# A change to a kernel

A Trainium2 kernel in raw Bass for eight cores. Each change is traced through the code before it is run; then its result is given, and at the end why.

## The inputs

From the reference program:

~~~python
kernel_name = 'mk_hybrid_d1_jaxref_r8_25d5ce'
~~~

The reference program's inputs, by name, type and shape, before any split over the cores:

~~~text
L0_attn_a_x: float32 [2, 1024, 128]
L0_attn_a_w_qkv: float32 [8, 16, 48]
L0_attn_a_w_proj: float32 [8, 16, 16]
L0_attn_a_b_proj: float32 [128]
L0_attn_b_ln1_g: float32 [128]
L0_attn_b_ln1_b: float32 [128]
L0_attn_b_w_qkv: float32 [128, 384]
L0_attn_b_b_qkv: float32 [384]
L0_attn_b_w_out: float32 [128, 128]
L0_attn_b_b_out: float32 [128]
L0_attn_b_ln2_g: float32 [128]
L0_attn_b_ln2_b: float32 [128]
L0_attn_b_w1: float32 [128, 512]
L0_attn_b_b1: float32 [512]
L0_attn_b_w2: float32 [512, 128]
L0_attn_b_b2: float32 [128]
L0_ffn_router_w: float32 [8, 128]
L0_ffn_w1: float32 [8, 512, 128]
L0_ffn_b1: float32 [8, 512]
L0_ffn_w2: float32 [8, 128, 512]
L0_ffn_b2: float32 [8, 128]
~~~

## The kernel

This version passes the check below. Parts that the changes do not touch are left out, as marked.

~~~python
from contextlib import ExitStack
import numpy as np
import concourse.bass as bass
from concourse import mybir
F32 = mybir.dt.float32
F32R = mybir.dt.float32r
BF16 = mybir.dt.bfloat16
ALU = mybir.AluOpType
ACT = mybir.ActivationFunctionType
AX = mybir.AxisListType.X
P = 128
B, N, CORES = 2, 1024, 8
OWN = B * N // CORES
BK = 64
TQ = OWN + BK
NT = N // P
H, D = 16, 8
SCALE = float(D) ** -0.5
EPS = 1e-5
PAIRS, QUADS = H // 2, H // 4
E, FF = 8, 512
FC = FF // P
WINDOWS = OWN // BK
GROUPS, ROWS = 4, 32
ONES_HI, ONES_LO = 3 * D, 3 * D + 1
KT2 = NT // 2
OWN_AT = BK
COLS0 = ((0, OWN_AT, P), (1, OWN_AT + P, P), (2, 0, BK))
COLS1 = ((0, 0, P), (1, P, P))
FIRST = dict(ident=P, wk=P, wq=P, rows1=1, maskg=GROUPS, hmask=2, pad=1)
SECOND = dict(wv=P)
LATER = dict(wpa=P, bpa=P, rw=E, b1e=E * FC, colb=12, maskh=H, hm=2,
             wqkvb=3 * P, bvb=P, bob=P, b2b=P, wob=P, w1b=FF, w2b=FC * P)
# ... lines 34 to 80 stand in the diff
    return sum(x[0] == "max" for x in SLOTTED[:SLOTTED.index(("max", p, c)) + 1])
def offsets(sizes):
    at, found = 0, {}
    for name, n in sizes.items():
# ... lines 85 to 87 left out
def build(nc, dram, out):
    with ExitStack() as ctx:
        def sb(name, shape, dt=F32, stack=ctx):
            return stack.enter_context(nc.sbuf_tensor(name, shape, dt))
        sems = {}
        def S(name):
            if name not in sems:
                sems[name] = ctx.enter_context(nc.semaphore(name))
            return sems[name]
# ... lines 97 to 104 left out
        ident, wk, wq, rows1, maskg, hmask = (c1[k] for k in ("ident", "wk", "wq", "rows1", "maskg", "hmask"))
        wv = c4["wv"]
# ... lines 107 to 114 left out
        X = sb("X", [P, NT, P])
        XN = sb("XN", [P, NT, P])
        HN = sb("HN", [P, 3, P])
        rs = sb("rs", [P, 3, H])
        st = sb("st", [P, NT, 6])
        mv = sb("mv", [P, NT, 2])
        rstd = sb("rstd", [P, NT])
        rstd2 = sb("rstd2", [P, 3])
        mhalf = sb("mhalf", [P, NT])
# ... lines 124 to 127 left out
        warmth = sb("warmth", [P, 512], BF16)
        XT = sb("XT", [P, N])
        WR = [sb(f"WR{j}", [P, 2, FF]) for j in range(2)]
        WH = sb("WH", [P, E, 2, FF], F32R)
# ... lines 132 to 153 stand in the diff
            XH = sb("XH", [P, TQ], F32R, two)
            XL = sb("XL", [P, TQ], F32R, two)
            CB = sb("CB", [P, E, TQ], F32, two)
            L = sb("L", [P, 3, E], F32, two)
            beats = sb("beats", [P, 3, E, E], BF16, two)
            ties = sb("ties", [P, 3, E, E], BF16, two)
            rank = sb("rank", [P, 3, E], F32, two)
            lmax = sb("lmax", [P, 3], F32, two)
            apart = sb("apart", [P, 3], F32, two)
            ratios = sb("ratios", [P, 3], F32, two)
            comb = sb("comb", [P, 3, E], F32, two)
            cres = sb("cres", [P, 3, E], F32, two)
            combT = sb("combT", [E, TQ], F32, two)
            yw = [sb(f"yw{j}", [P, TQ], F32, two) for j in range(2)]
            acc = sb("acc", [P, TQ], F32, two)
            with ExitStack() as hidden:
                G = [sb(f"G{j}", [P, FC, TQ], F32, hidden) for j in range(2)]
                GH = [sb(f"GH{j}", [P, FC, TQ], F32R, hidden) for j in range(2)]
                GL = [sb(f"GL{j}", [P, FC, TQ], F32R, hidden) for j in range(2)]
            QF = sb("QF", [P, OWN], F32, two)
            QM = sb("QM", [P, WINDOWS, H, BK], F32, two)
            KT = sb("KT", [P, TQ], F32, two)
            Vb = sb("Vb", [P, WINDOWS, H, 32], F32, two)
            PB = [sb(f"PB{j}", [P, 4, P], F32, two) for j in range(4)]
            PT = [sb(f"PT{j}", [P, 4, P], F32, two) for j in range(4)]
            mxb = sb("mxb", [P, 4, PAIRS // 2], F32, two)
            OTb = sb("OTb", [P, 2, QUADS, P], F32, two)
# ... lines 181 to 187 stand in the diff
        block = ctx.enter_context(nc.Block())
        LATE_TURNS = 2 * WINDOWS - 2
        WITH_HALO, ALONE = ((0, P), (1, P), (2, BK)), ((0, P), (1, P))
        NORM_TILES = dict(na=tuple((t, P) for t in range(NT)), n0=WITH_HALO, nb=WITH_HALO,
# ... lines 192 to 203 left out
        def norm_apply(ve, tag, x, dst, i, rstd_count):
            t, n = NORM_TILES[tag][i]
            ve.wait_ge(S("norm_rstd"), rstd_count)
            nc.vector.tensor_scalar(dst[0:n, t, :], x[0:n, t, :], mv[0:n, t, 0:1], rstd[0:n, t:t + 1],
                                    ALU.subtract, ALU.mult).then_inc(S(f"{tag}_normed"), 1)
# ... lines 209 to 215 left out
        def copy_sums(act, tag, dst, done):
            for i, (t, n) in enumerate(NORM_TILES[tag]):
                act.wait_ge(S("norm_stats"), norm_at[tag] + i + 1)
                nc.scalar.activation(dst[0:n, t, :], sums(tag)(t, n), ACT.Copy).then_inc(S(done), 1)
        RSTD_AT = dict(na=0, n0=2, nb=3, nb2=5, n1=6)
        def norm_vector(ve, tag, x, dst, ready, copied):
# ... lines 222 to 228 left out
            for i in range(len(tiles)):
                ve.wait_ge(S(copied), i + 1)
                norm_apply(ve, tag, x, dst, i, RSTD_AT[tag] + 1)
        def norm_guard(ve, lo, hi, moments, to, scale, eps):
            ve.wait_ge(S("norm_moments"), moments)
            nc.vector.tensor_scalar(to[:, lo:hi], mv[:, lo:hi, 1], scale, eps, ALU.mult, ALU.add).then_inc(S("norm_guarded"), 1)
# ... lines 235 to 237 left out
        def keep_warm(n, bank=5):
            for _ in range(n):
                nc.tensor.matmul(ps[:, bank, :], warmth[:, 0:P], warmth[:, :], start=True, stop=True)
        def turn(pe, src, cols, bank, normed):
            for i, (t, at, n) in enumerate(cols):
                pe.wait_ge(S(normed), i + 1)
                last = nc.tensor.transpose(ps[:, bank, at:at + n], src[0:n, t, :], ident[0:n, 0:n])
# ... lines 245 to 249 left out
        class Mixture:
# ... lines 251 to 258 left out
            def tensor(self, pe):
                n, e0 = self.n, self.e0
                def up(e):
                    for f in range(FC):
# ... lines 263 to 265 left out
                        for k, (a, x) in enumerate(((WH, XH), (WL, XH), (WH, XL))):
                            if e == 0 and f == 0 and k == 2:
                                pe.wait_ge(self.sem("xl"), 1)
                            ins = nc.tensor.matmul(ps[:, UB[f], 0:n], a[:, e, 0, w], x[:, 0:n],
                                                   start=(k == 0), stop=(k == 2))
                        ins.then_inc(S("up_done"), 1)
                        if (e, f) == COMBINE_AT:
                            pe.wait_ge(self.sem("weights"), 1)
                            for t, at, k in self.cols:
                                last = nc.tensor.transpose(ps[0:E, TB, at:at + k], comb[0:k, t, :], ident[0:k, 0:k])
                            last.then_inc(self.sem("combT_full"), 1)
                def down(e):
# ... lines 278 to 285 left out
                    for half in range(2):
# ... lines 287 to 301 left out
                        for f in chunks:
                            ins = product(f, WH, GL, 2)
                    ins.then_inc(S("down_done"), 1)
                pe.wait_ge(S(self.residual), len(self.cols))
                for t, at, k in self.cols:
                    last = nc.tensor.transpose(ps[:, YB[0], at:at + k], X[0:k, t, :], ident[0:k, 0:k])
                last.then_inc(S("residual_turned"), 1)
                keep_warm(*self.warm)
                for i, (t, at, k) in enumerate(self.cols):
                    pe.wait_ge(S(self.normed), i + 1)
                    for bank in (CBB, TB):
                        last = nc.tensor.transpose(ps[:, bank, at:at + k], XN[0:k, t, :], ident[0:k, 0:k])
# ... lines 314 to 316 left out
                for t, at, k in self.cols:
                    last = nc.tensor.matmul(ps[0:k, CBB, t * E:(t + 1) * E], XT[:, at:at + k], rw, start=True, stop=True)
# ... lines 319 to 333 left out
                for t, at, k in self.cols:
                    nc.tensor.matmul(sums("nb")(t, k), yw[(E - 1) % 2][:, at:at + k], ident, start=False, stop=True,
                                     skip_group_check=True).then_inc(self.sem("y_turned"), 1)
# ... lines 337 to 411 left out
            def route(self, ve, first_half, second_half):
                done = self.sem("route")
                count = [0]
# ... lines 415 to 421 left out
                for t, _, k in self.cols:
                    ins = nc.vector.tensor_copy(L[0:k, t, :], ps[0:k, CBB, t * E:(t + 1) * E])
# ... lines 424 to 457 left out
                both = step(nc.vector.scalar_tensor_tensor(c, r, 0.0, c, ALU.is_equal, ALU.add))
# ... lines 459 to 462 left out
            def sync(self, sp):
# ... lines 464 to 467 left out
                sp.dma_start(CB[:, :, 0:self.n], combs.unsqueeze(0).broadcast_to([P, E, self.n])).then_inc(self.sem("cb_in"), 16)
# ... lines 469 to 482 left out
        def _(sp):
# ... lines 484 to 489 left out
            def weights_in(e):
                if e >= 2:
                    sp.wait_ge(S("w_low"), 4 * (e - 1))
# ... lines 493 to 506 left out
        def _(g):
# ... lines 508 to 513 left out
            def split_weights(first_chunk, last_chunk):
                for chunk in range(first_chunk, last_chunk):
                    e, i = chunk // 4, chunk % 4
                    if i == 0:
                        g.wait_ge(S(f"w_in{e % 2}"), 16 * (e // 2 + 1))
                    c = (slice(None), i // 2, slice(256 * (i % 2), 256 * (i % 2) + 256))
                    wh, wl, raw = WH[:, e][c], WL[:, e][c], WR[e % 2][c]
                    nc.gpsimd.tensor_copy(wh, raw).then_inc(S("w_high"), 1)
# ... lines 522 to 528 stand in the diff
                j, par = p % 2, p % 2
                heads = mp[:, j, :, :].rearrange("p t (g r) -> p t g r", g=GROUPS)[:, :, 2 * j:2 * j + 2, :]
                g.wait_ge(S("max_done"), max_number(p, 4))
                nc.gpsimd.tensor_scalar(ms[:, par, 2, :], hmask, mxh[:, par:par + 1], None, ALU.mult).then_inc(S("max_halo"), 1)
                g.wait_ge(S("max_own"), p + 1)
                g.wait_ge(S("max_halo"), p + 1)
                nc.gpsimd.tensor_copy(heads[:, :, :, ONES_HI], ms[:, par, :, :]).then_inc(S("max_high"), 1)
# ... lines 536 to 559 stand in the diff
            mix0.gpsimd(g)
            norm_power(g, 0, 3, RSTD_AT["nb"] + 1, rstd2)
            norm_power(g, 0, 3, RSTD_AT["nb"] + 2, rstd)
            g.wait_ge(S("later_in"), 16)
# ... lines 564 to 567 left out
            for w, h in ((1, slice(8, H)), (2, slice(0, H)), (3, slice(0, H))):
                nh = h.stop - h.start
                nc.gpsimd.tensor_tensor(QM[:, w, h, :], QF[:, w * BK:(w + 1) * BK].unsqueeze(1).broadcast_to([P, nh, BK]),
                                        maskh[:, h].unsqueeze(2).broadcast_to([P, nh, BK]), ALU.mult).then_inc(S("qm_late"), 1)
            g.wait_ge(S("hbv_set"), 1)
            g.wait_ge(S("vb_scaled"), 2)
            for w0, w1, bias in ((0, 1, hbv), (1, WINDOWS, bvb)):
                v = Vb[:, w0:w1, :, 0:D]
                nc.gpsimd.tensor_tensor(v, v, bias.rearrange("p (h d) -> p h d", h=H).unsqueeze(1)
                                        .broadcast_to([P, w1 - w0, H, D]), ALU.add).then_inc(S("vb_out"), 1)
            g.wait_ge(S("m0_x"), 2)
            g.wait_ge(S("norm_rstd"), RSTD_AT["nb"] + 2)
            for t, n in ALONE:
                nc.gpsimd.tensor_scalar(XN[0:n, t, :], X[0:n, t, :], mv[0:n, t, 0:1], rstd[0:n, t:t + 1],
                                        ALU.subtract, ALU.mult).then_inc(S("nb_normed"), 1)
            g.wait_ge(S("nb_normed"), 2)
            nc.gpsimd.tensor_tensor(XN[:, 0:2, :], XN[:, 0:2, :], bob.unsqueeze(1).broadcast_to([P, 2, P]),
# ... lines 585 to 587 left out
            nc.gpsimd.tensor_tensor(XN[:, 0:2, :], XN[:, 0:2, :], b2b.unsqueeze(1).broadcast_to([P, 2, P]),
                                    ALU.add).then_inc(S("xn_biased"), 1)
            g.wait_ge(S("xn_biased"), 2)
            nc.gpsimd.tensor_tensor(X[:, 0:2, :], X[:, 0:2, :], XN[:, 0:2, :], ALU.add).then_inc(S("x_plus"), 1)
            norm_power(g, 0, 2, RSTD_AT["n1"] + 1, rstd)
            mix1.gpsimd(g)
        @block.scalar
# ... lines 595 to 601 stand in the diff
            nc.scalar.activation(exact[:, :], halves[:, 0:EXACT], ACT.Copy).then_inc(S("exact_out"), 1)
            act.wait_ge(S("na_turned"), 1)
            nc.scalar.activation(XT[:, 0:512], ps[:, 0, :], ACT.Copy).then_inc(S("xt_first"), 1)
# ... lines 605 to 621 stand in the diff
            k_high(0)
# ... lines 623 to 656 stand in the diff
            for t, at, n in COLS0:
                act.wait_ge(S("o_back"), t + 1)
                nc.scalar.activation(XT[:, at:at + n], ps[:, BACK[t], 0:n], ACT.Copy).then_inc(S("o_xt"), 1)
            nc.scalar.activation(warm[:, :], mhalf[:, 0:1], ACT.Gelu)
            copy_sums(act, "n0", X, "x1")
            mix0.scalar(act)
            nc.scalar.activation(warm[:, :], mhalf[:, 0:1], ACT.Exp)
            copy_sums(act, "nb", X, "m0_x")
            act.wait_ge(S("b_turned"), 1)
            nc.scalar.activation(XT[:, 0:TQ], ps[:, TB, 0:TQ], ACT.Identity, bias=colb[:, LN1B:LN1B + 1],
# ... lines 667 to 672 left out
            nc.scalar.activation(KT[:, P:TQ], ps[:, 4, P:TQ], ACT.Identity, bias=colb[:, BKC:BKC + 1]).then_inc(S("bk_out"), 1)
            act.wait_ge(S("b_q"), 2)
            nc.scalar.activation(QF[:, :], ps[:, 5, 0:OWN], ACT.Identity, bias=colb[:, BQ:BQ + 1]).then_inc(S("bq_out"), 1)
            def b_exp(u):
                act.wait_ge(S("b_shifted"), u + 1)
                nc.scalar.activation(PB[u % 4][:, :, :], PB[u % 4][:, :, :], ACT.Exp).then_inc(S("b_exp"), 1)
            def b_pt(u):
# ... lines 680 to 682 left out
                nc.scalar.activation(PT[u % 4][:, :, :], ps[:, 4 + u % 2, :].rearrange("p (a n) -> p a n", a=4),
                                     ACT.Copy).then_inc(S("b_pt"), 1)
            def b_xt(t):
                act.wait_ge(S("ob_back"), t + 1)
                nc.scalar.activation(XT[:, t * P:(t + 1) * P], ps[:, 2 + t, 0:P], ACT.Copy).then_inc(S("ob_xt"), 1)
            def b_out(u):
# ... lines 689 to 691 left out
                nc.scalar.activation(OTb[:, w // 2, 2 * i:2 * i + 2, at:at + BK],
                                     ps[:, 6 + i, 0:2 * BK].rearrange("p (q n) -> p q n", q=2),
                                     ACT.Copy).then_inc(S("ob_out"), 1)
# ... lines 695 to 715 left out
            nc.scalar.activation(XT[:, 0:OWN], ps[:, TB, 0:OWN], ACT.Identity, bias=colb[:, LN2B:LN2B + 1],
                                 scale=colb[:, LN2G:LN2G + 1]).then_inc(S("b2_xt"), 1)
            for f in range(FC):
                act.wait_ge(S("mlp_up"), f + 1)
                nc.scalar.activation(Gb[:, f, :], ps[:, f, 0:OWN], ACT.Gelu, bias=colb[:, B1C + f:B1C + f + 1])\
# ... lines 721 to 723 left out
            for t in range(2):
                act.wait_ge(S("m1_y_turned"), t + 1)
                nc.scalar.activation(X[:, t, :], sums("nb")(t, P), ACT.Copy).then_inc(S("m1_x"), 1)
        @block.vector
# ... lines 728 to 734 stand in the diff
                        ve.wait_ge(S(f"x_in{half}"), 16)
                    norm_moments(ve, "na", of_x, t)
                for t in range(4 * half, 4 * half + 4):
                    norm_aggregate(ve, "na", t)
# ... lines 739 to 745 left out
            nc.vector.tensor_copy(XT[:, 512:1024], ps[:, 1, :]).then_inc(S("xt_second"), 1)
            def k_low(i):
                c = slice(512 * i, 512 * i + 512)
                ve.wait_ge(S("k_high"), i + 1)
                nc.vector.tensor_tensor(KL[:, c], ps[:, KB[i], :], KH[:, c], ALU.subtract).then_inc(S("k_low"), 1)
            k_low(0)
            ve.wait_ge(S("q_high"), 1)
            nc.vector.tensor_tensor(QLO[:, :], ps[:, QB, 0:TQ], QHI[:, :], ALU.subtract).then_inc(S("q_low"), 1)
            k_low(1)
            def head_norm(q, bank):
# ... lines 756 to 760 left out
                for i, (t0, t1, n) in enumerate(((0, 2, P), (2, 3, BK))):
# ... lines 762 to 764 left out
                    nc.vector.tensor_tensor(
                        HN[0:n, t0:t1, 32 * q:32 * q + 32].rearrange("p t (h d) -> p t h d", h=4), o[:, :, :, 0:D],
                        r.unsqueeze(3).broadcast_to([n, t1 - t0, 4, D]), ALU.mult).then_inc(S("o_normed"), 1)
            seen = 0
            for item in SLOTTED:
                banks = MB[slot_of(item)]
                if item[0] == "max":
                    _, p, c = item
                    seen += 1
                    par, scores = p % 2, ps[:, banks[0]:banks[1] + 1, :]
# ... lines 775 to 788 left out
            for t, _, n in COLS0:
                ve.wait_ge(S("o_turned"), QUADS + t)
                nc.vector.reciprocal(rs[0:n, t, 4 * QUADS - 4:4 * QUADS],
                                     ps[0:n, LAST[t], 0:P].rearrange("p (h c) -> p h c", h=4)[:, :, D]).then_inc(S("rs_ready"), 1)
            for t, _, n in COLS0:
                ve.wait_ge(S("rs_ready"), 2 * QUADS - 1 + t)
                nc.vector.tensor_tensor(
                    HN[0:n, t, P - 32:P].rearrange("p (h d) -> p h d", h=4),
                    ps[0:n, LAST[t], 0:P].rearrange("p (h c) -> p h c", h=4)[:, :, 0:D],
                    rs[0:n, t, 4 * QUADS - 4:4 * QUADS].unsqueeze(2).broadcast_to([n, 4, D]), ALU.mult).then_inc(S("o_normed"), 1)
# ... lines 799 to 808 left out
            for t, n in WITH_HALO:
                ve.wait_ge(S("m0_x"), t + 1)
                nc.vector.tensor_scalar(HN[0:n, t, :], X[0:n, t, :], mv[0:n, t, 0:1], rstd2[0:n, t:t + 1],
                                        ALU.subtract, ALU.mult).then_inc(S("nb1_normed"), 1)
            ve.wait_ge(S("b_q"), 1)
            def spread(w, i):
                h = slice(8 * i, 8 * i + 8)
                q = ps[:, 3, w * BK:(w + 1) * BK].unsqueeze(1).broadcast_to([P, 8, BK])
                nc.vector.scalar_tensor_tensor(QM[:, w, h, :], q, colb[:, BQ:BQ + 1], maskh[:, h].unsqueeze(2).broadcast_to([P, 8, BK]),
                                               ALU.add, ALU.mult).then_inc(S("qm_early"), 1)
# ... lines 819 to 833 left out
            def b_norm(t):
# ... lines 835 to 838 left out
                nc.vector.tensor_tensor(HN[:, t, :].rearrange("p (h d) -> p h d", h=H), o[:, :, 0:D],
                                        rs[:, t, :].unsqueeze(2).broadcast_to([P, H, D]), ALU.mult).then_inc(S("ob_normed"), 1)
# ... lines 841 to 848 left out
            for t, u in enumerate(range(LATE_TURNS, 2 * WINDOWS)):
                b_pt(u)
                b_norm(t)
            norm_vector(ve, "nb2", XN, HN, "b_projected", "xb")
            norm_vector(ve, "n1", X, XN, "mlp_down", "x3")
            mix1.vector(ve)
# ... lines 855 to 861 stand in the diff
                nc.tensor.transpose(ps[:, 0, OWN_AT + t * P:OWN_AT + (t + 1) * P], XN[:, t, :], ident)
            pe.wait_ge(S("na_normed"), 4)
            halo_and_rest = ps[:, 0:2, :].rearrange("p b n -> p (b n)")[:, 0:2 * TQ].rearrange("p (a n) -> p a n", a=2)[:, :, 0:BK]
            nc.tensor.transpose(halo_and_rest, XN[:, 2, :], ident)
            nc.tensor.transpose(ps[:, 0, TQ + BK:512], XN[:, 3, :], ident).then_inc(S("na_turned"), 1)
            pe.wait_ge(S("na_normed"), NT)
            for t in range(4, NT):
                last = nc.tensor.transpose(ps[:, 1, (t - 4) * P:(t - 3) * P], XN[:, t, :], ident)
            last.then_inc(S("na_turned"), 1)
            for i in range(2):
                pe.wait_ge(S(("xt_first", "xt_second")[i]), 1)
                nc.tensor.matmul(ps[:, KB[i], :], wk, XT[:, 512 * i:512 * i + 512], start=True, stop=True).then_inc(S("k_full"), 1)
# ... lines 874 to 907 stand in the diff
                at = SLOTTED.index(item)
                if at == 0:
                    pe.wait_ge(S("q_low"), 1)
                if at == 1:
                    pe.wait_ge(S("k_low"), 2)
                if at < 2:
                    return
                before = SLOTTED[at - 2]
                if before[0] == "max":
                    pe.wait_ge(S("max_done"), max_number(*before[1:]))
                else:
                    pe.wait_ge(S("o_normed"), 2 * (before[1] + 1))
            def do_max(p, c):
# ... lines 921 to 929 stand in the diff
                        last = nc.tensor.matmul(ps[:, banks[h], :], QA0[r, q, at:at + P], KS[r, q, 512 * i:512 * i + 512],
                                                start=True, stop=True)
                else:
                    pe.wait_ge(S("halo_spread"), q + 1)
                    both = QHB0[:, q, 2 * j:2 * j + 2, :].rearrange("p h n -> p (h n)")
                    for i in range(2):
                        last = nc.tensor.matmul(ps[:, banks[i], :], both, KS[:, q, 512 * i:512 * i + 512], start=True, stop=True)
                last.then_inc(S("max_full"), 1)
            def do_norm(q):
                bank = MB[slot_of(("norm", q))][0]
                slot_free(("norm", q))
                pe.wait_ge(S("o_out"), q + 1)
                for t, at, n in COLS0:
                    last = nc.tensor.transpose(ps[0:n, bank, t * P:(t + 1) * P], OT[:, q, at:at + n], ident)
# ... lines 944 to 998 stand in the diff
            pe.wait_ge(S("unit_out"), len(UNITS))
            pe.wait_ge(S("o_normed"), 2 * QUADS - 2)
            pe.wait_ge(S("x_biased"), 3)
            for t, n in ALONE:
                put_residual("n0", X, t, n)
            for i, (t, at, n) in enumerate(COLS0):
                pe.wait_ge(S("o_out"), QUADS + i)
                nc.tensor.transpose(ps[0:n, LAST[t], 0:P], OT[:, QUADS - 1, at:at + n], ident).then_inc(S("o_turned"), 1)
            put_residual("n0", X, *WITH_HALO[-1])
            for t, at, n in COLS0:
                pe.wait_ge(S("o_normed"), 2 * QUADS - 1 + t)
                nc.tensor.transpose(ps[:, BACK[t], 0:n], HN[0:n, t, :], ident[0:n, 0:n]).then_inc(S("o_back"), 1)
            keep_warm(1)
            pe.wait_ge(S("later_in"), 16)
            for t, at, n in COLS0:
                pe.wait_ge(S("o_xt"), t + 1)
                nc.tensor.matmul(sums("n0")(t, n), XT[:, at:at + n], wpa, start=False, stop=True, skip_group_check=True)\
# ... lines 1016 to 1020 left out
            turn(pe, HN, COLS0, TB, "nb1_normed").then_inc(S("b_turned"), 1)
            keep_warm(3, 3)
            pe.wait_ge(S("b_xt"), 1)
            nc.tensor.matmul(ps[:, 1, 0:P], wqkvb[:, P:2 * P], XT[:, 0:P], start=True, stop=True).then_inc(S("b_k"), 1)
            nc.tensor.matmul(ps[:, 3, 0:OWN], wqkvb[:, 0:P], XT[:, BK:TQ], start=True, stop=True).then_inc(S("b_q"), 1)
            nc.tensor.matmul(ps[:, 4, P:TQ], wqkvb[:, P:2 * P], XT[:, P:TQ], start=True, stop=True).then_inc(S("b_k"), 1)
            nc.tensor.matmul(ps[:, 5, 0:OWN], wqkvb[:, 0:P], XT[:, BK:TQ], start=True, stop=True).then_inc(S("b_q"), 1)
            def b_all_values():
                for w in range(WINDOWS):
                    last = nc.tensor.matmul(ps[:, 6, w * P:(w + 1) * P], XT[:, w * BK:w * BK + P], wqkvb[:, 2 * P:3 * P],
                                            start=True, stop=True)
                last.then_inc(S("b_v"), 1)
            def b_scores(u):
# ... lines 1034 to 1044 left out
                for a in range(4):
                    h = 2 * (4 * i + a)
                    last = nc.tensor.matmul(ps[:, u % 4, a * P:(a + 1) * P], QM[:, w, h:h + 2, :].rearrange("p j n -> p (j n)"),
                                            KT[:, w * BK:w * BK + P], start=False, stop=(a == 3), skip_group_check=True)
                last.then_inc(S("b_scored"), 1)
            def b_turn(u):
# ... lines 1051 to 1053 left out
                for a in range(4):
                    last = nc.tensor.transpose(ps[:, 4 + u % 2, a * P:(a + 1) * P], PB[u % 4][:, a, :], ident)
                last.then_inc(S("b_pturned"), 1)
            def b_values(u):
# ... lines 1058 to 1066 left out
                for g in range(8):
                    last = nc.tensor.matmul(ps[32 * (g % 4):32 * (g % 4) + 32, 6 + i, (g // 4) * BK:(g // 4 + 1) * BK],
# ... lines 1069 to 1071 left out
            def b_heads(t):
                pe.wait_ge(S("b_shifted"), 5 + t)
                for q in range(QUADS):
                    if q % 2 == 0:
                        pe.wait_ge(S("ob_out"), 4 * t + 3 + q // 2)
                    last = nc.tensor.transpose(ps[:, t, q * P:(q + 1) * P], OTb[:, t, q, :], ident)
# ... lines 1078 to 1115 left out
            for f in range(FC):
                pe.wait_ge(S("mlp_gelu"), f + 1)
                for t in range(2):
                    ins = nc.tensor.matmul(sums("n1")(t, P), Gb[:, f, t * P:(t + 1) * P], w2b[:, f, :],
# ... lines 1120 to 1124 left out
def kernel(**inputs):
# ... lines 1126 to 1139 left out
    selkh, selkl, selqh, selql = (np.zeros((P, P), f32) for _ in range(4))
    for r in range(P):
        at = ROWS * (r % ROWS // D) + r % D
        selkh[r, at] = selkh[r, at + D] = selkl[r, at + 2 * D] = 1
        selqh[r, at] = selqh[r, at + 2 * D] = selql[r, at + D] = 1
    rows1 = np.zeros((P, 1), f32)
    rows1[ONES_HI::ROWS] = rows1[ONES_LO::ROWS] = 1
    maskg = np.repeat(np.eye(GROUPS, dtype=f32), ROWS, axis=0)
# ... lines 1148 to 1170 left out
    shared = {
        "first": pack(FIRST, dict(ident=np.eye(P, dtype=f32), wk=wqkv[:, P:2 * P], wq=wqkv[:, 0:P], rows1=rows1,
                                  maskg=maskg, hmask=hmask, pad=np.zeros((P, 1), f32)), f32),
# ... lines 1174 to 1184 left out
    for c in range(CORES):
        row, start = c // (CORES // B), OWN * (c % (CORES // B))
        order = np.roll(np.arange(N), BK - start)
        order = np.concatenate([order[BK:TQ], order[0:BK], order[TQ:]])
# ... lines 1189 to 1201 left out
~~~

## The check

Each version is built for the chip and then run in the instruction-level simulator with its race detector on. The run must end, and the outputs must be finite and agree with the reference within bounds. A version can fail by a data race, a semaphore race, a deadlock, NaN or inf, wrong values, a read of memory that it has not written, or a refusal by the build. The simulator fills memory that was never written with NaN and refuses most reads of bytes that still belong to an earlier tile. The race detector takes semaphore waits and drains, with what follows from them, as order. Queue order serves between TensorE's matmuls and transposes, except in the row-tile case below; on another engine it does not order a compute instruction's write after an earlier compute instruction's read, whatever the distance. It also counts as data races, when nothing orders them, two engines on one PSUM bank and 32-partition quadrant, reads included; two matmuls from different row tiles of one tiling mode into one bank and quadrant; and two Pool instructions in which different Q7 cores both read or both write the same 16 partitions, the cores being counted from each operand's start partition. A wait on an engine's compute instruction covers its earlier compute instructions. Most reads of SBUF or PSUM bytes last written under another tensor's name are refused, padding included.

## Change 1, to the kernel above

~~~diff
--- before.py
+++ after.py
@@ -34,47 +34,57 @@
 HALVES = dict(selkh=P, selkl=P, selqh=P, selql=P, identb=P, twoh=BK, causal=P, tri=E * E)
 EXACT = 5 * P + BK
 LN1G, LN1B, LN2G, LN2B, BQ, BKC, B1C = 0, 1, 2, 3, 4, 5, 6
-STACKS = [("k", 0, 0), ("q", 0), ("k", 0, 1), ("k", 1, 1), ("k", 1, 0), ("k", 2, 0), ("q", 1), ("q", 2),
-          ("k", 2, 1), ("k", 3, 1), ("k", 3, 0), ("q", 3), ("v", 0), ("v", 1)]
-STACK_BANKS = 4
-STACKED_BY = (3, 7, 9, 12)
-def units_of(q):
-    even, odd = 2 * q, 2 * q + 1
-    seq = [("own", even, g, a) for a in range(KT2) for g in (0, 1)]
-    seq += [("turn", odd), ("own", odd, 2, 0), ("own", odd, 3, 0)]
-    seq += [("halo", q, a) for a in range(KT2)]
-    seq += [("own", odd, 2, 1), ("own", odd, 3, 1), ("own", odd, 2, 2)]
-    if q < QUADS - 1:
-        seq += [("turn", odd + 1)]
-    return seq + [("own", odd, 3, 2), ("own", odd, 2, 3), ("own", odd, 3, 3)]
-UNITS = [("turn", 0)] + [u for q in range(QUADS) for u in units_of(q)]
+STACKS = [("k", 0, 0), ("k", 1, 0), ("q", 0), ("q", 1), ("k", 0, 1), ("k", 1, 1), ("k", 2, 0), ("k", 3, 0),
+          ("k", 2, 1), ("k", 3, 1), ("q", 2), ("q", 3), ("v", 0), ("v", 1)]
+STACK_BANK = (0, 2, 1, 3, 0, 1, 2, 3, 0, 1, 2, 3, 0, 1)
+COPIED = [("k", 0, 0), ("q", 0), ("k", 1, 0), ("k", 0, 1), ("q", 1), ("k", 1, 1)] + STACKS[6:]
+def copied(*stack):
+    return COPIED.index(stack) + 1
+def copied_quad(q):
+    return max(copied("k", q, 0), copied("k", q, 1), copied("q", q))
+def bank_before(s):
+    at = max((r for r in range(s) if STACK_BANK[r] == STACK_BANK[s]), default=None)
+    return 0 if at is None else copied(*STACKS[at])
+MAX = ("max",)
+AHEAD = [("stacks", 0, 4), MAX, MAX, ("stacks", 4, 6), MAX, ("stacks", 6, 8), MAX, ("stacks", 8, 10), MAX,
+         ("stacks", 10, 12), MAX, ("values", 0), MAX, ("values", 1), ("turn", 0)]
+def quad_order(q):
+    e, o, last = 2 * q, 2 * q + 1, q == QUADS - 1
+    more = [] if last else [MAX]
+    back = [("pv", q - 1, k) for k in range(4, NT)] if q else []
+    order = back[0:2] + [("own", e, 0)] + more + [("own", e, 1)] + more + back[2:4] + [("own", e, 2)] + more
+    if q:
+        order += [("turn", o), ("out", q - 1)]
+    order += [("own", e, 3)] + more
+    if not q:
+        order += [("turn", o)]
+    order += more + [("own", o, 0)] + more + [("own", o, 1)] + more + [("halo", q, 0), ("halo", q, 1)]
+    if q:
+        order += [("norm", q - 1)]
+    order += [("pv", q, 0), ("pv", q, 1), ("own", o, 2)] + 2 * more
+    if not last:
+        order += [("turn", e + 2)]
+    order += [("pv", q, 2), ("pv", q, 3), ("own", o, 3)] + more + [("halo", q, 2), ("halo", q, 3)] + more
+    return order
+def numbered(order):
+    count = 0
+    for item in order:
+        if item == MAX:
+            item = ("max", count // 5, count % 5)
+            count += 1
+        yield item
+MAIN = list(numbered(AHEAD + [x for q in range(QUADS) for x in quad_order(q)]))
+UNITS = []
+for item in MAIN:
+    if item[0] == "own":
+        UNITS += [item + (0,), item + (1,)]
+    elif item[0] in ("turn", "halo"):
+        UNITS.append(item)
 RING = 3
+WARM_UNTIL = 7
+SLOTTED = [x for x in MAIN if x[0] in ("max", "norm")]
 def unit_at(*unit):
     return UNITS.index(unit)
-PV_AFTER = [(("halo", 0, 3), 0), (("own", 1, 2, 1), 1), (("own", 1, 3, 2), 2), (("own", 1, 2, 3), 3),
-            (("own", 2, 1, 0), 4), (("own", 2, 0, 1), 5), (("own", 2, 1, 1), 6), (("own", 2, 0, 2), 7)]
-VALUES_AFTER, NORM_AFTER = ("own", 0, 0, 3), ("own", 1, 3, 0)
-MAX_AHEAD = 7
-def in_quad(unit, q):
-    return (unit[0], unit[1] + (q if unit[0] == "halo" else 2 * q)) + unit[2:]
-def extras(unit):
-    todo = []
-    done = UNITS.index(unit)
-    for i in range(MAX_AHEAD, 5 * PAIRS):
-        n = i - MAX_AHEAD
-        if 2 * n + n // 5 == done:
-            todo.append(("max", i // 5, i % 5))
-    for q in range(QUADS):
-        todo += [("pv", q, k) for at, k in PV_AFTER if in_quad(at, q) == unit]
-        if q and unit == in_quad(VALUES_AFTER, q):
-            todo.append(("values", q - 1))
-        if q and unit == in_quad(NORM_AFTER, q):
-            todo.append(("norm", q - 1))
-    return todo
-AHEAD = [("stack", 0), ("stack", 2), ("max", 0, 0), ("max", 0, 1), ("stack", 4), ("max", 0, 2), ("max", 0, 3), ("stack", 6),
-         ("max", 0, 4), ("stack", 8), ("max", 1, 0), ("stack", 10), ("values", 0), ("max", 1, 1), ("values", 1)]
-MAIN = AHEAD + [x for u in UNITS for x in extras(u)]
-SLOTTED = [x for x in MAIN if x[0] in ("max", "norm")]
 def slot_of(item):
     return SLOTTED.index(item) % 2
 def max_number(p, c):
@@ -132,22 +142,22 @@
         WL = sb("WL", [P, E, 2, FF], F32R)
         with ExitStack() as one:
             exact = sb("exact", [P, EXACT], F32R, one)
+            KH = sb("KH", [P, N], F32R, one)
+            KL = sb("KL", [P, N], F32R, one)
+            QHI = sb("QHI", [P, TQ], F32R, one)
+            QLO = sb("QLO", [P, TQ], F32R, one)
             KS = sb("KS", [P, QUADS, N], F32R, one)
             QA0 = sb("QA0", [P, QUADS, TQ], F32R, one)
-            QM1 = sb("QM1", [P, GROUPS, TQ], F32R, one)
+            QA1 = sb("QA1", [P, TQ], F32R, one)
             QHB0 = sb("QHB0", [P, QUADS, GROUPS, BK], F32R, one)
+            QHB1 = sb("QHB1", [P, GROUPS, BK], F32R, one)
             Vs = sb("Vs", [P, NT, H, 32], F32, one)
             OT = sb("OT", [P, QUADS, TQ], F32, one)
+            EX = sb("EX", [P, KT2, GROUPS, 2, TQ], F32, one)
             mxa = sb("mxa", [P, 2, 2, 2, 2], F32, one)
             mxh = sb("mxh", [P, 2], F32, one)
             ms = sb("ms", [P, 2, 3, 2], F32, one)
             mp = sb("mp", [P, 2, 3, P], F32R, one)
-            with ExitStack() as early:
-                KH = sb("KH", [P, N], F32R, early)
-                KL = sb("KL", [P, N], F32R, early)
-                QHI = sb("QHI", [P, TQ], F32R, early)
-                QLO = sb("QLO", [P, TQ], F32R, early)
-            EX = sb("EX", [P, KT2, GROUPS, 2, TQ], F32, one)
         selkh, selkl, selqh, selql, identr = (exact[:, P * i:P * i + P] for i in range(5))
         twohr = exact[:, 5 * P:EXACT]
         with ExitStack() as two:
@@ -181,7 +191,7 @@
             Gb = sb("Gb", [P, FC, OWN], F32, two)
         ps = ctx.enter_context(nc.psum_tensor("ps", [P, 8, 512], F32))
         OB, MB = 3, ((4, 5), (6, 7))
-        KB, QB = (4, 6), 5
+        KB, QB, WARM = (4, 6), 5, 7
         LAST = (6, 5, 7)
         BACK = (0, 6, 3)
         UB, YB, CBB, TB = (0, 1, 2, 3), (4, 5, 6, 7), 6, 7
@@ -522,7 +532,7 @@
                     g.wait_ge(S("w_high"), chunk + 1)
                     nc.gpsimd.tensor_tensor(wl, raw, wh, ALU.subtract).then_inc(S("w_low"), 1)
             def halo_queries(q):
-                g.wait_ge(S("stack_out"), STACKS.index(("q", q)) + 1)
+                g.wait_ge(S("stack_out"), copied("q", q))
                 nc.gpsimd.tensor_tensor(QHB0[:, q, :, :], QA0[:, q, 0:BK].bitcast(F32).unsqueeze(1).broadcast_to([P, GROUPS, BK]),
                                         maskg.unsqueeze(2).broadcast_to([P, GROUPS, BK]), ALU.mult).then_inc(S("halo_spread"), 1)
             def max_parts(p):
@@ -536,24 +546,39 @@
                 g.wait_ge(S("max_high"), p + 1)
                 nc.gpsimd.tensor_tensor(heads[:, :, :, ONES_LO], ms[:, par, :, :], heads[:, :, :, ONES_HI], ALU.subtract)\
                   .then_inc(S("max_low"), 1)
-            split_weights(0, 2)
+            def halo_shifted(p, before, count):
+                j = p % 2
+                r = slice(2 * ROWS * j, 2 * ROWS * (j + 1))
+                g.wait_ge(S(before), count)
+                g.wait_ge(S("unit_out"), unit_at("turn", p) + 1)
+                nc.gpsimd.tensor_tensor(QHB1[r, 2 * j:2 * j + 2, :],
+                                        QA1[r, 0:BK].bitcast(F32).unsqueeze(1).broadcast_to([2 * ROWS, 2, BK]),
+                                        maskg[r, 2 * j:2 * j + 2].unsqueeze(2).broadcast_to([2 * ROWS, 2, BK]),
+                                        ALU.mult).then_inc(S("halo_set"), 1)
+                g.wait_ge(S("halo_set"), p + 1)
+            split_weights(0, 1)
             halo_queries(0)
-            split_weights(2, 4)
+            split_weights(1, 3)
             g.wait_ge(S("parts_clear"), 2)
             max_parts(0)
             halo_queries(1)
+            halo_shifted(0, "halo_spread", 2)
             g.wait_ge(S("later_in"), 16)
             nc.gpsimd.tensor_tensor(hbk[:, :], colb[:, BKC:BKC + 1], hm[:, 0:1], ALU.mult).then_inc(S("hbk_set"), 1)
             nc.gpsimd.tensor_scalar(hbv[:, :], bvb, hm[:, 1:2], None, ALU.mult).then_inc(S("hbv_set"), 1)
             for t, n in ((0, P), (1, P), (2, BK)):
                 nc.gpsimd.tensor_tensor(X[0:n, t, :], X[0:n, t, :], bpa[0:n, :], ALU.add).then_inc(S("x_biased"), 1)
             max_parts(1)
+            split_weights(3, 4)
+            halo_shifted(1, "w_low", 4)
             split_weights(4, 6)
             for p in range(2, PAIRS):
                 if p % 2 == 0 and p + 2 < PAIRS:
                     halo_queries(p // 2 + 1)
                 max_parts(p)
-                split_weights(3 * p, 3 * p + 3)
+                split_weights(3 * p, 3 * p + 2)
+                halo_shifted(p, "w_low", 3 * p + 2)
+                split_weights(3 * p + 2, 3 * p + 3)
             split_weights(3 * PAIRS, 4 * E)
             norm_power(g, 0, 3, RSTD_AT["n0"] + 1, rstd)
             nc.gpsimd.memset(L[:, :, :], 0.0).then_inc(S("l_clear"), 1)
@@ -595,7 +620,6 @@
         def _(act):
             act.wait_ge(S("consts_set"), 1)
             nc.scalar.activation(warm[:, :], mhalf[:, 0:1], ACT.Exp)
-            act.wait_ge(S("parts_clear"), 2)
             act.wait_ge(S("first_in"), 16)
             nc.scalar.activation(wq, wq, ACT.Copy, scale=SCALE).then_inc(S("wq_scaled"), 1)
             act.wait_ge(S("halves_in"), 16)
@@ -605,17 +629,18 @@
             def k_high(i):
                 act.wait_ge(S("k_full"), i + 1)
                 nc.scalar.activation(KH[:, 512 * i:512 * i + 512], ps[:, KB[i], :], ACT.Copy).then_inc(S("k_high"), 1)
-            def stack_out(s):
-                kind, bank = STACKS[s][0], s % STACK_BANKS
+            def stack_out(stack):
+                s = STACKS.index(stack)
+                kind, bank = stack[0], STACK_BANK[s]
                 act.wait_ge(S("stacked"), s + 1)
                 if kind == "k":
-                    _, q, i = STACKS[s]
+                    _, q, i = stack
                     nc.scalar.activation(KS[:, q, 512 * i:512 * i + 512], ps[:, bank, :], ACT.Identity, bias=rows1)\
                       .then_inc(S("stack_out"), 1)
                 elif kind == "q":
-                    nc.scalar.activation(QA0[:, STACKS[s][1], :], ps[:, bank, 0:TQ], ACT.Copy).then_inc(S("stack_out"), 1)
+                    nc.scalar.activation(QA0[:, stack[1], :], ps[:, bank, 0:TQ], ACT.Copy).then_inc(S("stack_out"), 1)
                 else:
-                    i = STACKS[s][1]
+                    i = stack[1]
                     act.wait_ge(S("vs_set"), 1)
                     nc.scalar.activation(Vs[:, 4 * i:4 * i + 4, :, 0:D].rearrange("p m h d -> p (m h) d"),
                                          ps[:, bank, :].rearrange("p (m d) -> p m d", d=D), ACT.Copy).then_inc(S("stack_out"), 1)
@@ -623,34 +648,39 @@
             act.wait_ge(S("q_full"), 1)
             nc.scalar.activation(QHI[:, :], ps[:, QB, 0:TQ], ACT.Copy).then_inc(S("q_high"), 1)
             k_high(1)
-            for s in range(len(STACKS)):
-                stack_out(s)
+            for stack in COPIED:
+                stack_out(stack)
             def values_out(q):
                 act.wait_ge(S("pv_done"), NT * (q + 1))
                 nc.scalar.activation(OT[:, q, :], ps[:, OB, 0:TQ], ACT.Copy).then_inc(S("o_out"), 1)
-            for k, unit in enumerate(UNITS):
+            def turn_out(p):
+                k, r = unit_at("turn", p), slice(2 * ROWS * (p % 2), 2 * ROWS * (p % 2 + 1))
                 act.wait_ge(S("unit_full"), k + 1)
-                scores = ps[:, k % RING, :]
-                if unit[0] == "turn":
-                    for g in (2 * (unit[1] % 2), 2 * (unit[1] % 2) + 1):
-                        r = slice(ROWS * g, ROWS * g + ROWS)
-                        last = nc.scalar.activation(QM1[r, g, :], scores[r, 0:TQ], ACT.Copy)
-                    last.then_inc(S("unit_out"), 1)
-                elif unit[0] == "own":
-                    _, p, g, a = unit
+                nc.scalar.activation(QA1[r, :], ps[r, k % RING, 0:TQ], ACT.Copy).then_inc(S("unit_out"), 1)
+            def own_exp(p, a):
+                for h in range(2):
+                    k, g = unit_at("own", p, a, h), 2 * (p % 2) + h
                     if p >= 2:
                         act.wait_ge(S("pv_done"), NT * (p // 2 - 1) + 2 * a + 2)
-                    nc.scalar.activation(EX[:, a, g, :, OWN_AT:TQ], scores.rearrange("p (b n) -> p b n", b=2), ACT.Exp)\
+                    act.wait_ge(S("unit_full"), k + 1)
+                    nc.scalar.activation(EX[:, a, g, :, OWN_AT:TQ], ps[:, k % RING, :].rearrange("p (b n) -> p b n", b=2), ACT.Exp)\
                       .then_inc(S("unit_out"), 1)
-                else:
-                    _, q, a = unit
-                    if q:
-                        act.wait_ge(S("pv_done"), NT * (q - 1) + 2 * a + 2)
-                    nc.scalar.activation(EX[:, a, :, :, 0:BK], scores.rearrange("p (b g n) -> p g b n", b=2, g=GROUPS), ACT.Exp)\
-                      .then_inc(S("unit_out"), 1)
-                for item in extras(unit):
-                    if item[0] == "values":
-                        values_out(item[1])
+            def halo_exp(q, a):
+                k = unit_at("halo", q, a)
+                if q:
+                    act.wait_ge(S("pv_done"), NT * (q - 1) + 2 * a + 2)
+                act.wait_ge(S("unit_full"), k + 1)
+                nc.scalar.activation(EX[:, a, :, :, 0:BK], ps[:, k % RING, :].rearrange("p (b g n) -> p g b n", b=2, g=GROUPS), ACT.Exp)\
+                  .then_inc(S("unit_out"), 1)
+            for item in MAIN:
+                if item[0] == "turn":
+                    turn_out(item[1])
+                if item[0] == "own":
+                    own_exp(*item[1:])
+                if item[0] == "halo":
+                    halo_exp(*item[1:])
+                if item[0] == "out":
+                    values_out(item[1])
             for t, at, n in COLS0:
                 act.wait_ge(S("pv_done"), NT * QUADS)
                 nc.scalar.activation(OT[:, QUADS - 1, at:at + n], ps[:, OB, at:at + n], ACT.Copy).then_inc(S("o_out"), 1)
@@ -728,7 +758,7 @@
         def _(ve):
             nc.vector.memset(warmth[:, :], 0.0).then_inc(S("warmth_set"), 1)
             nc.vector.memset(mp[:, :, :, :].rearrange("p j t c -> p (j t c)").bitcast(F32), 0.0).then_inc(S("parts_clear"), 1)
-            nc.vector.memset(QM1[:, :, :].rearrange("p g n -> p (g n)").bitcast(F32), 0.0).then_inc(S("parts_clear"), 1)
+            nc.vector.memset(QHB1[:, :, :].rearrange("p g n -> p (g n)").bitcast(F32), 0.0).then_inc(S("parts_clear"), 1)
             for half in range(2):
                 for t in range(4 * half, 4 * half + 4):
                     if t % 4 == 0:
@@ -855,7 +885,7 @@
         @block.tensor
         def _(pe):
             pe.wait_ge(S("warmth_set"), 1)
-            keep_warm(18)
+            keep_warm(20, WARM)
             pe.wait_ge(S("first_in"), 16)
             for t in range(2):
                 pe.wait_ge(S("na_normed"), t + 1)
@@ -874,34 +904,35 @@
                 if i == 0:
                     pe.wait_ge(S("wq_scaled"), 1)
                     nc.tensor.matmul(ps[:, QB, 0:TQ], wq, XT[:, 0:TQ], start=True, stop=True).then_inc(S("q_full"), 1)
-            def do_stack(first_of_two):
-                two = (first_of_two, first_of_two + 1)
-                for part in range(2):
-                    for s in two:
-                        bank, q = s % STACK_BANKS, STACKS[s][1]
-                        r = slice(ROWS * q, ROWS * q + ROWS)
-                        if part == 0 and s >= STACK_BANKS:
-                            pe.wait_ge(S("stack_out"), s - STACK_BANKS + 1)
-                        if STACKS[s][0] == "k":
-                            i = STACKS[s][2]
-                            c = slice(512 * i, 512 * i + 512)
-                            pe.wait_ge(S("exact_out"), 1)
-                            pe.wait_ge(S("k_low" if part else "k_high"), i + 1)
-                            ins = nc.tensor.matmul(ps[:, bank, :], (selkh, selkl)[part][r, :], (KH, KL)[part][r, c],
-                                                   start=(part == 0), stop=(part == 1))
-                        else:
-                            pe.wait_ge(S("q_low" if part else "q_high"), 1)
-                            ins = nc.tensor.matmul(ps[:, bank, 0:TQ], (selqh, selql)[part][r, :], (QHI, QLO)[part][r, :],
-                                                   start=(part == 0), stop=(part == 1))
-                        if part:
-                            ins.then_inc(S("stacked"), 1)
+            def do_stacks(first_one, last_one):
+                groups = [range(s, s + 2) for s in range(first_one, last_one, 2)]
+                for two in groups:
+                    for part in range(2):
+                        for s in two:
+                            bank, q = STACK_BANK[s], STACKS[s][1]
+                            r = slice(ROWS * q, ROWS * q + ROWS)
+                            if part == 0 and bank_before(s):
+                                pe.wait_ge(S("stack_out"), bank_before(s))
+                            if STACKS[s][0] == "k":
+                                i = STACKS[s][2]
+                                c = slice(512 * i, 512 * i + 512)
+                                pe.wait_ge(S("exact_out"), 1)
+                                pe.wait_ge(S("k_low" if part else "k_high"), i + 1)
+                                ins = nc.tensor.matmul(ps[:, bank, :], (selkh, selkl)[part][r, :], (KH, KL)[part][r, c],
+                                                       start=(part == 0), stop=(part == 1))
+                            else:
+                                pe.wait_ge(S("q_low" if part else "q_high"), 1)
+                                ins = nc.tensor.matmul(ps[:, bank, 0:TQ], (selqh, selql)[part][r, :], (QHI, QLO)[part][r, :],
+                                                       start=(part == 0), stop=(part == 1))
+                            if part:
+                                ins.then_inc(S("stacked"), 1)
             def do_values(i):
                 s = STACKS.index(("v", i))
-                pe.wait_ge(S("stack_out"), s - STACK_BANKS + 1)
+                pe.wait_ge(S("stack_out"), bank_before(s))
                 pe.wait_ge(S("second_in"), 16)
                 for t in range(4):
                     m = 4 * i + t
-                    last = nc.tensor.matmul(ps[:, s % STACK_BANKS, t * P:(t + 1) * P], XT[:, m * P:(m + 1) * P], wv,
+                    last = nc.tensor.matmul(ps[:, STACK_BANK[s], t * P:(t + 1) * P], XT[:, m * P:(m + 1) * P], wv,
                                             start=True, stop=True)
                 last.then_inc(S("stacked"), 1)
             def slot_free(item):
@@ -921,9 +952,11 @@
                 q, j = p // 2, p % 2
                 banks = MB[slot_of(("max", p, c))]
                 slot_free(("max", p, c))
+                if 2 <= 5 * p + c < WARM_UNTIL:
+                    keep_warm(2, banks[0])
                 if c < 4:
                     t, i = c % 2, c // 2
-                    pe.wait_ge(S("stack_out"), 2 if p == 0 and i == 0 else STACKED_BY[q])
+                    pe.wait_ge(S("stack_out"), copied("q", 0) if p == 0 and i == 0 else copied_quad(q))
                     for h in range(2):
                         r = slice(ROWS * (2 * j + h), ROWS * (2 * j + h + 1))
                         at = OWN_AT + P * t
@@ -944,55 +977,68 @@
                 last.then_inc(S("o_turned"), 1)
             def do_pv(q, k):
                 a, b = k // 2, k % 2
-                pe.wait_ge(S("unit_out"), 1 + max(unit_at("own", 2 * q + 1, 3, a), unit_at("halo", q, a)))
+                pe.wait_ge(S("unit_out"), 1 + max(unit_at("own", 2 * q + 1, a, 1), unit_at("halo", q, a)))
                 if k == 0 and q:
                     pe.wait_ge(S("o_out"), q)
                 for h in range(4):
                     last = nc.tensor.matmul(ps[32 * h:32 * h + 32, OB, 0:TQ], Vs[:, k, 4 * q + h, :], EX[:, a, h, b, :],
                                             start=(k == 0), stop=(k == NT - 1))
                 last.then_inc(S("pv_done"), 1)
-            def do_turn(bank, p):
-                q, j = p // 2, p % 2
+            def ring_free(k):
+                if k >= RING:
+                    pe.wait_ge(S("unit_out"), k - RING + 1)
+            def do_turn(p):
+                q, j, k = p // 2, p % 2, unit_at("turn", p)
+                bank = k % RING
+                if p == 0:
+                    pe.wait_ge(S("stack_out"), len(STACKS))
+                ring_free(k)
                 nc.tensor.matmul(ps[:, bank, 0:TQ], identr, QA0[:, q, :], start=True, stop=False, skip_group_check=True)
                 pe.wait_ge(S("max_low"), p + 1)
                 for t, at, n in COLS0:
                     last = nc.tensor.matmul(ps[:, bank, at:at + n], mp[:, j, t, :], identr if t < 2 else twohr,
                                             start=False, stop=(t == 2), skip_group_check=True)
-                return last
-            def do_own(bank, p, g, a):
+                last.then_inc(S("unit_full"), 1)
+            def do_own(p, a):
+                k = unit_at("own", p, a, 0)
                 pe.wait_ge(S("unit_out"), unit_at("turn", p) + 1)
                 for b in range(2):
                     at = P * (2 * a + b)
-                    last = nc.tensor.matmul(ps[:, bank, OWN * b:OWN * (b + 1)], KS[:, p // 2, at:at + P], QM1[:, g, OWN_AT:TQ],
-                                            start=True, stop=True, skip_group_check=True)
-                return last
-            def do_halo(bank, q, a):
-                pe.wait_ge(S("unit_out"), unit_at("turn", 2 * q + 1) + 1)
+                    for h in range(2):
+                        g = 2 * (p % 2) + h
+                        r = slice(ROWS * g, ROWS * g + ROWS)
+                        if b == 0:
+                            ring_free(k + h)
+                        ins = nc.tensor.matmul(ps[:, (k + h) % RING, OWN * b:OWN * (b + 1)], KS[r, p // 2, at:at + P], QA1[r, OWN_AT:TQ],
+                                               start=True, stop=True, skip_group_check=True)
+                        if b:
+                            ins.then_inc(S("unit_full"), 1)
+            def do_halo(q, a):
+                k = unit_at("halo", q, a)
+                ring_free(k)
+                pe.wait_ge(S("halo_set"), 2 * q + 2)
                 for b in range(2):
                     at = P * (2 * a + b)
-                    last = nc.tensor.matmul(ps[:, bank, OWN * b:OWN * (b + 1)], KS[:, q, at:at + P],
-                                            QM1[:, :, 0:BK], start=True, stop=True, skip_group_check=True)
-                return last
-            for item in AHEAD:
-                if item[0] == "stack":
-                    do_stack(item[1])
-                elif item[0] == "values":
+                    last = nc.tensor.matmul(ps[:, k % RING, OWN * b:OWN * (b + 1)], KS[:, q, at:at + P],
+                                            QHB1[:, :, :].rearrange("p g n -> p (g n)"), start=True, stop=True, skip_group_check=True)
+                last.then_inc(S("unit_full"), 1)
+            for item in MAIN:
+                if item[0] == "stacks":
+                    do_stacks(*item[1:])
+                if item[0] == "values":
                     do_values(item[1])
-                else:
+                if item[0] == "max":
                     do_max(*item[1:])
-            pe.wait_ge(S("stack_out"), len(STACKS))
-            for k, unit in enumerate(UNITS):
-                if k >= RING:
-                    pe.wait_ge(S("unit_out"), k - RING + 1)
-                fill = dict(turn=do_turn, own=do_own, halo=do_halo)[unit[0]]
-                fill(k % RING, *unit[1:]).then_inc(S("unit_full"), 1)
-                for item in extras(unit):
-                    if item[0] == "max":
-                        do_max(*item[1:])
-                    if item[0] == "pv":
-                        do_pv(*item[1:])
-                    if item[0] == "norm":
-                        do_norm(item[1])
+                if item[0] == "turn":
+                    do_turn(item[1])
+                if item[0] == "own":
+                    do_own(*item[1:])
+                if item[0] == "halo":
+                    do_halo(*item[1:])
+                if item[0] == "pv":
+                    do_pv(*item[1:])
+                if item[0] == "norm":
+                    do_norm(item[1])
             for k in range(4, NT):
                 do_pv(QUADS - 1, k)
             pe.wait_ge(S("max_done"), 5 * PAIRS)
~~~

### Trace

1. The diff in order.
- Order tables: `STACKS`, `STACK_BANK` (banks 0-3), `COPIED`, `bank_before`, `AHEAD`, `quad_order` and `UNITS` replace the old sequence tables; `WARM_UNTIL` is added.
- SBUF: `QM1` goes; `QA1 [P,TQ]` and `QHB1 [P,4,64]` come; `KH, KL, QHI, QLO` stop sharing bytes with `EX`.
- `WARM = 7` for the opening `keep_warm`.
- Pool: new `halo_shifted(p, before, count)` writes `QHB1`, reads `QA1`, increments `halo_set`; the weight splitting is regrouped.
- ACT: loses its `parts_clear` wait, copies stacks in `COPIED` order, writes `QA1` by `turn_out`, and walks `MAIN`.
- Vector: the memset now clears `QHB1`.
- PE: `do_stacks`, row-tiled `do_own`, `do_halo` on `QHB1` and `halo_set`, `ring_free`, and extra warm matmuls in `do_max`.

2. Space. In `one`: 2816 + 8192 + 2560 + 16384 + 5120 + 1280 + 4096 + 1024 + 16384 + 5120 + 40960 + 120 + 3072 = 107128 bytes. Printed outer tensors: X 4096, XN 4096, HN 1536, XT 4096, WR 8192, WH and WL 65536, warmth 1024, about 550 of statistics, about 11000 of packed constants, and perhaps 1792 for halves. The sum is near 209000 against about 212800. Some declarations are left out, so no overflow can be shown.

3. Stack banks. Does any stack overwrite an uncopied bank? Among the stacks, banks 0-3 are first used by s = 0, 2, 1, 3. s=4 (bank 0) waits for `copied("k",0,0)` = 1; s=5 (bank 1) for `copied("q",0)` = 2; s=6 (bank 2) for 3; s=7 (bank 3) for 5; s=12 (bank 0) for the copy of s=8. ACT copies in `COPIED` order, so each count names the right copy. The q stacks of part 0 need `q_high`, and each pair goes to two different banks, so two row tiles never share one. `pe.wait_ge(S("stack_out"), bank_before(s))` closes this.

4. Warm matmuls. Bank 7 is first used otherwise by max 1. In `do_max` the warm matmuls follow `slot_free`, so the Vector reader has finished; they stand in TensorE queue order before `start=True` matmuls. Closed.

5. `do_own`. For own(0,0), k=1: h=0 goes to bank 1 and h=1 to bank 2, row tiles 0 and 32. Each bank is freed by `ring_free(k + h)`, and b=1 reuses the same row tile in the same bank. The second `start=True` clears bits but not data, as the Trainium skill's PSUM text states, so the first half survives.

6. `QA1` reuse. turn_out(2) rewrites rows 0-63, which own(0,a) read on PE and halo_shifted(0) read on Pool. ACT waits for `unit_full` of turn 2, which covers earlier PE work. PE turn 2 waited for `max_low` 3, issued on Pool after halo_shifted(0) and its `halo_set` wait. Ordered.

7. Pool cores. halo_shifted(1) starts at partition 64, so its cores differ from those of instructions starting at 0. It is preceded by a wait on `w_low` 4 and followed by `g.wait_ge(S("halo_set"), p + 1)`; for p=2 the leading count is 3*2+2 = 8, which is what `split_weights(6, 8)` reaches. Both sides are fenced.

8. Progress. halo_shifted(0) waits for turn 0, which needs `max_low` 1, from max_parts(0) before it. halo_shifted(1) waits for turn 1, which needs `max_low` 2, from max_parts(1) before it. halo(0,0) needs `halo_set` 2, after turn 1. own_exp(2,a) waits for `pv_done` 2a+2; pv(0,4) and pv(0,5) precede own(2,0), and pv(0,6) and pv(0,7) precede own(2,2). No cycle appears.

9. The lost ACT wait on `parts_clear` served `QM1`, which ACT wrote. `QHB1` is cleared by Vector, and Pool waits for `parts_clear` 2 before its first write. Pool's `halo_set` then carries that order to PE. Closed.

10. `QHB1` reuse. There is one buffer for all quads: halo_shifted(p) writes rows 64j to 64j+63, groups 2j and 2j+1, with j = p % 2. Does something keep halo_shifted(2) behind the last reader of quad 0? `quad_order(0)` ends with own(1,2), two maxes, `("turn", 2)`, pv(0,2), pv(0,3), own(1,3), a max, halo(0,2), halo(0,3), a max. So turn 2 stands before halo(0,2) and halo(0,3).

11. halo_shifted(2) waits for `w_low` 8, Pool's own count, and `unit_out` at `unit_at("turn", 2) + 1`. `UNITS` follows `MAIN`, so that count is reached when ACT has copied turn 2, before the units own(1,3), halo(0,2) and halo(0,3).

12. Could an earlier Pool wait bring the order? max_parts(2) waits for `max_done` of max (2,4), number 14 from zero. `AHEAD` holds maxes 0-6; quad 0 issues 7 to 13 by own(1,1), then 14 and 15 before turn 2. That also lies before the halo units. `halo_queries(2)` waits for a stack copy. split_weights(6,8) waits for a weight DMA of e=1, loaded without the `w_low` wait that applies from e >= 2. None depends on halo(0,3).

13. The other direction: halo(0,2) and halo(0,3) wait for `halo_set` 2 and for ring slots, already satisfied without halo_shifted(2). So the Pool write to `QHB1[0:64, 0:2, :]` and the PE reads `QHB1[:, :, :]` in those units have no semaphore path either way. The same holds for turn 4 and turn 6 in quads 1 and 2. Odd p is safe: turn 3 follows halo(0,3) on PE.

14. Weighing. The one certain fault is the unordered reuse of `QHB1`, Pool writing while TensorE may still read; it is absent from the semaphore order on every schedule. Mixed query values could also spoil the halo scores, but the race would be reported first. The forecast is a data race.

Verdict before the run: it fails with a data race (chance of passing: 5 in 100).

### Result

The version failed with a data race.

~~~text
RaceCondition: Single-core race (core 0)
WRITE(QHB1) without proper synchronization with prior op READ(QHB1) which is PE instruction #173, but this WRITE is only synchronized with PE instructions through #157.
Prior Instruction I-1884 :  PE Matmult out=[dt.float32@ps_set+256:[[4096, 128], [1, 256]]] in=[dt.float32r@QHB1_set:[[256, 128], [1, 256]], dt.float32r@KS_set+640:[[4096, 128], [1, 128]]] start_tensor_calc=True stop_tensor_calc=True tile_size=(128, 128) tile_position=(0, 0)  update:S[unit_full]++1
Current Instruction I-166 :  PL TensorTensor wait:S[unit_out]>=19 out=[dt.float32r@QHB1_set:[[256, 64], [1, 128]]] in=[dt.float32@QA1_set:[[320, 64], [0, 2], [1, 64]], dt.float32@first_set+385:[[392, 64], [1, 2], [0, 64]]] op=AluOpType.mult  update:S[halo_set]++1
~~~

## Trying a fix

Steps 10 to 13 found this. Pool I-166 is `halo_shifted(2)`, whose `unit_out` wait of 19 covers unit 18, turn 2. PE #173 reads `KS` at column 640, so it is halo(0,2), unit 21. The rewrite must also follow halo(0,3), unit 22, and its counterparts before turns 4 and 6.

~~~diff
--- before.py
+++ after.py
@@ -552,4 +552,6 @@
                 g.wait_ge(S(before), count)
                 g.wait_ge(S("unit_out"), unit_at("turn", p) + 1)
+                if p >= 2:
+                    g.wait_ge(S("unit_out"), unit_at("halo", p // 2 - 1, 3) + 1)
                 nc.gpsimd.tensor_tensor(QHB1[r, 2 * j:2 * j + 2, :],
                                         QA1[r, 0:BK].bitcast(F32).unsqueeze(1).broadcast_to([2 * ROWS, 2, BK]),
~~~

For p=2 the count becomes 23: ACT reaches it only after `unit_full` of halo(0,3), hence after every quad-0 read of `QHB1`. Turns 4 and 6 gain the same order. The new risk is a deadlock, but the old quad's halo units need only `halo_set` 2q+2, and the next turn's `max_low` comes from later Pool work. Left-out Vector waits or another hidden race remain possible; passing is likely. Chance of passing: 80 in 100.

The patched version passed the check.

The run confirms the added `unit_out` wait; nothing was run on a chip. It cures the fault, at the cost of the overlap: Pool fills `QHB1` for pair 2, and starts its later work, only after ACT's `halo_exp(0, 3)`. For odd p the wait adds nothing, since turn p is a later unit. The forecast's "need only `halo_set` 2q+2" is false: those units also wait in `ring_free(k)`. The counterparts of halo(0,3) are halo(1,3) and halo(2,3), which stand after turns 4 and 6 in `MAIN`, not before them; the order is gained by `halo_shifted(4)` and `halo_shifted(6)`, not by the turns.

## Why change 1 failed

The deciding rule is the check's: a write on another engine needs a wait path from the last earlier read. Before the change ACT wrote the halo queries into `QM1` when it copied a turn, and `units_of` put all four halo units before `("turn", odd + 1)`, so that turn's `unit_full` covered their matmuls. The Trainium skill's architecture page calls unsynced concurrent access to one memory a real hazard, so a chip could multiply quad 0's keys by pair 2's queries (not run).

The trace in hindsight. Steps 10, 11 and 13 decided it. Step 12 is false at "split_weights(6,8) waits for a weight DMA of e=1": the wait stands under `if i == 0:`, and chunk 4 is in `split_weights(4, 6)`; chunks 6 and 7 have i = 2, 3. Step 3's "two row tiles never share one" holds only inside a pair: bank 1 takes ("q", 0) on rows 0-31, then ("k", 1, 1) on rows 32-63, ordered by `bank_before`. Step 5's "Each bank is freed by `ring_free(k + h)`" fails for the units it names: at k = 1 and 2, below `RING`, `ring_free` waits for nothing, and banks 1 and 2 are freed by the wait for all stack copies in turn 0. These slips leave the finding intact. Step 2 rested on left-out declarations; the build accepted this version, and the patched version declares the same buffers. Its passing run settles the doubts about banks, `QA1` and progress.

To carry over. When one staging buffer is reused across groups and an item of the next group is issued early, check that the count that releases its writer lies after the last reader of the old contents, not merely after the early item.
